# A change to a kernel

A Trainium2 kernel in raw Bass. Each change is traced through the code before it is run; then its result is given, and at the end why.

## The inputs

From the reference program:

~~~python
kernel_name = 'mk_decoder_postln_d1_seqx_r4_97d4a1'
~~~

The reference program's inputs, by name, type and shape:

~~~text
x: float32 [32, 128, 1024]
ctx_4096: float32 [32, 128, 1024]
L0_attn_wq: float32 [1024, 1024]
L0_attn_wk: float32 [256, 1024]
L0_attn_wv: float32 [256, 1024]
L0_attn_wo: float32 [1024, 1024]
L0_xattn_weight: float32 [128, 128, 3]
L0_ffn_A: float32 [8, 16, 1024]
L0_ffn_B: float32 [8, 1024, 16]
L0_ffn_Wr: float32 [8, 1024]
L0_ffn_br: float32 [8]
~~~

## The kernel

This version passes the check below. Parts that the changes do not touch are left out, as marked.

~~~python
from contextlib import ExitStack
import numpy as np
import concourse.bass as bass
from concourse import mybir
F32 = mybir.dt.float32
F32R = mybir.dt.float32r
ALU = mybir.AluOpType
ACT = mybir.ActivationFunctionType
AX = mybir.AxisListType
B, S, D = 32, 128, 1024
P = 128
KT = D // P
HEADS, KVH, DH = 32, 8, 32
NU = 2
NI = KVH // NU
NJ = HEADS // KVH
NC = NU * NJ
HALF = DH // 2
BANK = 512
KV = KVH * DH
NG = 3
SLOTS = NG * KT
R, H = 16, 8
HR = H * R
LOWW = HR + H
FFN_SCALE = float(H) * 2.0
LN_EPS = 1e-5
COS_EPS = 1e-8
MASKED = 1e30
TAPS = 3
CB = D // P
SIM_PAD = 16
SIM_TABLE = (0, 0, 1, 2, 2)
SB = 32
QB = S // SB
RUNS = [(-(-S * m // TAPS), S * (m + 1) // TAPS) for m in range(TAPS)]
EDGES = [RUNS[m][1] for m in range(TAPS - 1)]
TB = (3, 2, 1, 0)
assert [SIM_TABLE[2 * e + k] for e in range(2) for k in range(TAPS)] == \
    [(TAPS * c + k) // S for c in EDGES for k in range(TAPS)]
def after(t, per, k):
    return t * per + k
def arrivals(t, par):
    return (t - par) * (16 // 2) + 16
def wait(eng, sem, count):
    if isinstance(count, int) and count <= 0:
        return
    eng.wait_ge(sem, count)
def valid(t):
    return not isinstance(t, int) or 0 <= t < B
def at_step(t, n):
    return isinstance(t, int) and t == n
def steps(eng, step, first, last, lead, tail):
    lo, hi = first + lead, last - tail + 1
    assert lo % 2 == 0 and hi % 2 == 0
    for t in range(first, lo):
        step(t, t % 2)
    with eng.Fori(lo // 2, hi // 2) as i:
        step(i * 2, 0)
        step(i * 2 + 1, 1)
    for t in range(hi, last + 1):
        step(t, t % 2)
def later_weights(weights):
    lo = weights[:, NG * KT * BANK:2 * NG * KT * BANK]
    both = weights[:].rearrange("p (l m) -> p l m", l=2)
    rest = KT * D + D
    return (both[:, :, 0:KT * D].rearrange("p l (t n) -> p l t n", t=KT),
            both[:, :, KT * D:rest],
            lo[:, rest:rest + 2 * TAPS * P].rearrange("p (l n) -> p l n", l=2))
def build(nc, xT, x, ctx_in, wqkv, wo, wx, wa, wb, br, rope, mask, ident, out):
    ot_dram = nc.dram_tensor("ot_scratch", [B, P, D], F32, kind="Internal").ap()
    cs_dram = nc.dram_tensor("cs_scratch", [B, 2, D], F32, kind="Internal").ap()
    p_dram = nc.dram_tensor("p_scratch", [2, NU, P, QB, QB, NI, SB], F32, kind="Internal").ap()
    q_dram = nc.dram_tensor("q_scratch", [2, NU, P, NI, NJ, SB], F32, kind="Internal").ap()
    sim_dram = nc.dram_tensor("sim_scratch", [B, len(SIM_TABLE), D + SIM_PAD], F32, kind="Internal").ap()
    with ExitStack() as both:
        weights = both.enter_context(nc.sbuf_tensor("weights", [P, 2 * NG * KT * BANK], F32R))
        raw = both.enter_context(nc.sbuf_tensor("raw", [P, 2, D], F32))
        halves = both.enter_context(nc.sbuf_tensor("halves", [P, 2, 2, KT, S], F32R))
        wo_ps = [both.enter_context(nc.psum_tensor(f"wo_ps{n}", [P, BANK], F32)) for n in range(2)]
        xn0 = both.enter_context(nc.sbuf_tensor("xn0", [P, D], F32))
        handoff = (
            xn0, [both.enter_context(nc.semaphore(f"xn_in{n}")) for n in range(2)],
            [both.enter_context(nc.semaphore(f"o_in{n}")) for n in range(2)],
            both.enter_context(nc.semaphore("o_hi")),
            both.enter_context(nc.semaphore("o_lo")),
            both.enter_context(nc.semaphore("wo_done")),
            [both.enter_context(nc.semaphore(f"ot_out{n}")) for n in range(NU)],
            both.enter_context(nc.semaphore("ot_read")),
            both.enter_context(nc.semaphore("sim_made")),
            both.enter_context(nc.semaphore("sim_out")),
            (raw[:, 0, 0:D // 4], raw[:, 0, D // 4:BANK], raw[:, 0, BANK:D]))
        with ExitStack() as ctx:
            part1(nc, ctx, weights, raw, halves, wo_ps, handoff, xT, ctx_in, wqkv, wo, wx, wb,
                  rope, mask, ident, x, ot_dram, cs_dram, sim_dram, p_dram, q_dram)
        with ExitStack() as ctx:
            part2(nc, ctx, weights, raw, halves, wo_ps, handoff, x, wa, br, ident, ot_dram, sim_dram, out)
def part1(nc, ctx, weights, raw, halves, wo_ps, handoff, xT, ctx_in, wqkv, wo, wx, wb,
          rope, mask, ident, x, ot_dram, cs_dram, sim_dram, p_dram, q_dram):
    def sb(name, shape, dt=F32):
        return ctx.enter_context(nc.sbuf_tensor(name, shape, dt))
    def ps(name):
        return ctx.enter_context(nc.psum_tensor(name, [P, BANK], F32))
    def sem(name):
        return ctx.enter_context(nc.semaphore(name))
    w_sb = weights[:].rearrange("p (l g t n) -> p l g t n", l=2, g=NG, t=KT)
    xraw = raw[:].rearrange("p a (t s) -> p a t s", t=KT)
    xs = halves
    xn0, xn_in, o_in, o_hi, o_lo, wo_done, ot_out, ot_read, sim_made, sim_out, kept = handoff
    rope_t = sb("rope_t", [P, 2, 2, 1, DH])
    mask_t = sb("mask_t", [P, S])
# ... lines 112 to 127 left out
    blocks = sb("blocks", [P, NU, QB, QB, NI, SB])
    pt = sb("pt", [P, NU, NJ, QB, NI, SB])
    ot = sb("ot", [P, NU, BANK])
    ctx_t = sb("ctx_t", [P, (CB + 1) * S])
    sq = sb("sq", [P, D])
# ... lines 133 to 143 left out
    x_in = [sem("x_in0"), sem("x_in1")]
    c_in = sem("c_in")
    x_hi = sem("x_hi")
    x_lo = sem("x_lo")
    qkv_done = sem("qkv_done")
    rope_read = sem("rope_read")
    roped = sem("roped")
    k_turned = sem("k_turned")
    kt_in = sem("kt_in")
    q_turned = sem("q_turned")
    q_out = [sem(f"q_out{u}") for u in range(NU)]
    qt_in = [sem(f"qt_in{u}") for u in range(NU)]
    scored = sem("scored")
    masked = sem("masked")
    expd = sem("expd")
    inverted = sem("inverted")
    scaled = sem("scaled")
    v_in = sem("v_in")
    turned = sem("turned")
    p_out = [sem(f"p_out{u}") for u in range(NU)]
    p_in = [sem(f"p_in{u}") for u in range(NU)]
    pv_done = sem("pv_done")
    sq_done = sem("sq_done")
    nb_done = sem("nb_done")
    summed = sem("summed")
    cs_out = sem("cs_out")
    held = sem("held")
    later_in = [sem(f"later_in{n}") for n in range(3)]
    later_hi = sem("later_hi")
    later_lo = [sem("later_lo_dve"), sem("later_lo_pool")]
    cs_in = sem("cs_in")
    cs_edge = sem("cs_edge")
    root = sem("root")
    cos_step = sem("cos_step")
    LAST = B + 1
    LEAD, TAIL = 4, 4
    PERIOD = SLOTS // NC
    AHEAD = 4
    BEHIND = 2
    SCORE_AT = 5
    MOVES = 16 * QB
    SENT = 16 * 2
    STAGES = 4
    WK = 2
    GP = KT // WK
    PIECES = NG * GP
    HD = D // 2
    block = ctx.enter_context(nc.Block())
    def chunk(c):
        u, j = divmod(c, NC // NU)
        return u, TB[j], (TB[j] + 1) * SB
    def stage(n):
        u, i = divmod(n % STAGES, NI // WK)
        return blocks[:, u, i * 2:(i + 1) * 2].rearrange("p k j i q -> p k (j i q)")
    def w_piece(n, part):
        return w_sb[:, part, n // GP, (n % GP) * WK:(n % GP + 1) * WK, :]
    wo_sb, wb_sb, wx_sb = later_weights(weights)
    LATER = KT + 2
    BY_POOL = (1, 4, 8, 9)
    landing = [raw[:, 1], ctx_t[:, 0:D], sq[:]]
    def lands(n):
        return n % 3 if n < KT + 1 else 1
    def later_parts(n):
        src = landing[lands(n)]
        if n < KT:
            return [(src, wo_sb[:, 0, n], wo_sb[:, 1, n])]
        if n == KT + 1:
            return [(src, wb_sb[:, 0], wb_sb[:, 1])]
        return [(src[:, 0:TAPS * P], wx_sb[:, 0], wx_sb[:, 1])]
    def later_done(eng, n):
        by = n in BY_POOL
        wait(eng, later_lo[by], sum((m in BY_POOL) == by for m in range(n + 1)))
    QD = D // 4
    sqs, nbs, norm = nb[:, 0:QD + 1], nb[:, QD + 1:2 * QD + 1], nb[:, 2 * QD + 1:3 * QD + 2]
    own, right, ot_last = kept
    @block.sync
    def _(sp):
        def load_x(t, par):
            wait(sp, x_lo, after(t - 2, 2, 2))
            sp.dma_start(xraw[:, par], xT[t]).then_inc(x_in[par], 16)
        def load_ctx(t):
            wait(sp, sq_done, after(t - 1, 1, 1))
            wait(sp, nb_done, after(t - 1, 2, 2))
            first = ctx_in[t, 0, 0:1]
            sp.dma_start(ctx_t[:], bass.AP(tensor=first.tensor, offset=first.offset,
                                           ap=[[CB * S, P], [1, (CB + 1) * S]])).then_inc(c_in, 16)
        def move_v(t, par):
            wait(sp, pv_done, after(t - 2, NU, NU))
            wait(sp, rope_read, after(t, NG, 1))
            sp.dma_start(v_t[:, par], v_new[:]).then_inc(v_in, 16)
        def send_q(t, par, u):
            wait(sp, q_turned, after(t, NU, u + 1))
            sp.dma_start(q_dram[par, u], qb[u].rearrange("p (i j q) -> p i j q", i=NI, j=NJ)).then_inc(q_out[u], 16)
        def fetch_q(t, par, u):
            wait(sp, scored, after(t - 1, NU, u + 1))
            wait(sp, q_out[u], after(t, 16, 16))
            for i in range(NI):
                dst = qt[i * DH:(i + 1) * DH, u].rearrange("p (b n) -> p b n", b=QB)
                src = q_dram[par, u, :, i].rearrange("(b d) j q -> d b (j q)", b=QB)
                sp.dma_start(dst, src).then_inc(qt_in[u], 16)
        def send_p(a, par, u, part):
            keys, rows = ((slice(0, QB), slice(2, QB)), (slice(0, 2), slice(0, 2)))[part]
            wait(sp, turned, after(a, NC, NJ * u + 2 * part + 2))
            sp.dma_start(p_dram[par, u, :, keys, rows], blocks[:, u, keys, rows]).then_inc(p_out[u], 16)
        def fetch_p(a, par, u):
            if at_step(a, 0):
                sp.wait_ge(set_up, 2)
            wait(sp, pv_done, after(a - 1, NU, u + 1))
            wait(sp, p_out[u], after(a, SENT, SENT))
            for kb in range(QB):
                src = p_dram[par, u, :, kb, kb:].rearrange("(j k) b i q -> k j b i q", j=NJ)
                sp.dma_start(pt[kb * SB:(kb + 1) * SB, u, :, kb:], src).then_inc(p_in[u], 16)
        def load_later(n):
            if n == 0:
                wait(sp, x_lo, 2 * B)
            elif n == 1:
                wait(sp, sq_done, B)
                wait(sp, nb_done, 2 * B)
            elif n == 2:
                wait(sp, sq_done, B)
            else:
                later_done(sp, max(m for m in range(n) if lands(m) == lands(n)))
            dst, arrived = landing[lands(n)], later_in[lands(n)]
            if n < KT:
                sp.dma_start(dst, wo[:, n, :]).then_inc(arrived, 16)
            elif n == KT + 1:
                sp.dma_start(dst, wb).then_inc(arrived, 16)
            else:
                sp.dma_start(dst[:, 0:TAPS * P], wx).then_inc(arrived, 16)
        def load_o(t):
            wait(sp, x_lo, 2 * (B - 1 + t))
            if t == 1:
                later_done(sp, KT - 2)
            for u in range(NU):
                wait(sp, ot_out[u], after(t, 16, 16))
            sp.dma_start(raw[:, t], ot_dram[t]).then_inc(o_in[t], 16)
        def load_sums():
            sums = cs_dram[0, 0, 0:1]
            sp.wait_ge(cs_out, 16 * B)
            sp.wait_ge(summed, B)
            for dst, at, width in ((sqs, 0, QD + 1), (nbs, D, QD)):
                sp.dma_start(dst, bass.AP(tensor=sums.tensor, offset=sums.offset + at,
                                          ap=[[2 * D, B], [QD, 4], [1, width]])).then_inc(cs_in, 16)
        def store_zeros():
            sp.wait_ge(set_up, 1)
            for row in range(2):
                sp.dma_start(sim_dram[:, row, 0:1], zero[0:B, :],
                             allow_slow_non_contiguous=True).then_inc(sim_out, 16)
        def store_own():
            sp.wait_ge(sim_made, 1)
            sp.dma_start(sim_row(sim_dram, 2, 0), own).then_inc(sim_out, 16)
        sp.dma_start(xraw[:, 0], xT[0]).then_inc(x_in[0], 16)
        for n in range(PIECES):
            wait(sp, w_lo, n - STAGES + 1)
            sp.dma_start(stage(n), wqkv[n // GP, :, (n % GP) * WK:(n % GP + 1) * WK, :]).then_inc(w_in[n % STAGES], 16)
            if n == GP + 1:
                sp.dma_start(rope_t[:], rope).then_inc(consts_in, 16)
                sp.dma_start(mask_t[:], mask).then_inc(consts_in, 16)
                sp.dma_start(id_t[:], ident).then_inc(consts_in, 16)
        load_x(1, 1)
        load_ctx(0)
        store_zeros()
        def step(t, par):
            a, b = t - 1, t - 2
            if at_step(t, 0):
                load_x(2, 0)
                send_q(0, 0, 0)
                fetch_q(0, 0, 0)
            if valid(t + 1):
                load_ctx(t + 1)
            if at_step(t, B - 1):
                load_later(0)
                load_later(1)
                load_o(0)
            if valid(a):
                send_q(a, 1 - par, 1)
            if at_step(t, B):
                load_sums()
                load_later(5)
                load_later(6)
            if valid(b):
                send_p(b, par, 1, 1)
            if valid(a):
                fetch_q(a, 1 - par, 1)
            if valid(b):
                fetch_p(b, par, 1)
                wait(sp, ot_read, after(b, NU, 1))
                sp.dma_start(ot_dram[b, :, 0:BANK], ot[:, 0]).then_inc(ot_out[0], 16)
            if at_step(t, LAST):
                store_own()
            if at_step(t, B):
                load_later(7)
                load_later(8)
                load_o(1)
                wait(sp, q_out[1], 16 * B)
                sp.dma_start(xn0[:], x[0]).then_inc(xn_in[0], 16)
            if valid(t):
                wait(sp, sq_done, after(t, 1, 1))
                wait(sp, summed, after(t, 1, 1))
                sums = cs_dram[t, 0, 0:1]
                sp.dma_start(bass.AP(tensor=sums.tensor, offset=sums.offset, ap=[[CB, P], [D, 2], [1, CB]]),
                             csum[:]).then_inc(cs_out, 16)
                move_v(t, par)
            if at_step(t, B - 1):
                load_later(2)
            if valid(t + 2) and not at_step(t, 0):
                load_x(t + 2, par)
            if valid(a):
                send_p(a, 1 - par, 0, 0)
                send_p(a, 1 - par, 0, 1)
            if at_step(t, B - 1):
                load_later(3)
            if at_step(t, B):
                load_later(9)
            if valid(b) and not at_step(b, B - 1):
                wait(sp, ot_read, after(b, NU, 2))
                sp.dma_start(ot_dram[b, :, BANK:D], ot[:, 1]).then_inc(ot_out[1], 16)
            if at_step(t, B - 1):
                load_later(4)
            if valid(t) and not at_step(t, 0):
                send_q(t, par, 0)
            if valid(a):
                fetch_p(a, 1 - par, 0)
            if valid(t) and not at_step(t, 0):
                fetch_q(t, par, 0)
            if valid(a):
                send_p(a, 1 - par, 1, 0)
        steps(sp, step, 0, LAST, LEAD, TAIL)
        sp.wait_ge(ot_out[0], 16 * B)
        sp.wait_ge(ot_out[1], 16 * (B - 1))
    @block.tensor
    def _(pe):
        def project(t, par, g, k):
            if g == 0 and k == 0:
                wait(pe, x_lo, after(t, 2, 2))
            if k == 0:
                wait(pe, rope_read, after(t, NG, g - 1))
            if isinstance(t, int) and t == 0 and k % WK == 0:
                pe.wait_ge(w_lo, g * GP + k // WK + 1)
            for n, (xl, wl) in enumerate(((0, 0), (0, 1), (1, 0))):
                mm = pe.matmul(qkv_ps[(par + g) % 2][:], xs[:, par, xl, k], w_sb[:, wl, g, k],
                               start=(k == 0 and n == 0), stop=(k == KT - 1 and n == 2))
            if k == KT - 1:
                mm.then_inc(qkv_done, 1)
        def turn_k(t, par):
            wait(pe, roped, after(t, NG, 1))
            wait(pe, kt_in, after(t - 1, 1, 1))
            for u in range(NU):
                mm = pe.transpose(turn_ps[:, u * P:(u + 1) * P], rot1[:, par, KV + u * P:KV + (u + 1) * P], id_t[:])
            mm.then_inc(k_turned, 1)
        def score(a, par, u):
            wait(pe, qt_in[u], after(a, 16 * NI, 16 * NI))
            wait(pe, kt_in, after(a, 1, 1))
            wait(pe, masked, after(a, NC, NJ * u))
            for c in range(u * NJ, (u + 1) * NJ):
                _, tb, w = chunk(c)
                for i in range(NI):
                    rows = slice(i * DH, (i + 1) * DH)
                    mm = pe.matmul(s_ps[i][:, tb * P:tb * P + w], qt[rows, u, tb * P:(tb + 1) * P],
                                   kt[rows, par, u * P:u * P + w], start=True, stop=True,
                                   tile_position=(i * DH, 0))
            mm.then_inc(scored, 1)
        def weigh(a, par, u):
            wait(pe, p_in[u], after(a, MOVES, MOVES))
            if u == 0:
                wait(pe, v_in, after(a, 16, 16))
            wait(pe, ot_read, after(a, NU, u))
            for i in range(NI):
                g = NI * u + i
                mm = pe.matmul(pv_ps[32 * i:32 * i + 32, :].rearrange("d (j b q) -> d j b q", j=NJ, b=QB),
                               v_t[:, par, g * DH:(g + 1) * DH],
                               pt[:, u, :, :, i], start=True, stop=True,
                               tile_position=(0, 32 * i))
            mm.then_inc(pv_done, 1)
        def project_out(n, k):
            if n == 0 and k == 0:
                wait(pe, o_lo, 2)
            if n == 0:
                later_done(pe, k)
            if k == 0:
                wait(pe, rope_read, after(B - 1, NG, n + 2))
            for m, (ol, wl) in enumerate(((0, 0), (0, 1), (1, 0))):
                mm = pe.matmul(wo_ps[n][:], halves[:, 0, ol, k], wo_sb[:, wl, k, n * BANK:(n + 1) * BANK],
                               start=(k == 0 and m == 0), stop=(k == KT - 1 and m == 2))
            if k == KT - 1:
                mm.then_inc(wo_done, 1)
        def step(t, par):
            a, b = t - 1, t - 2
            if at_step(t, 0):
                for s in range(SLOTS):
                    if s == 2 * KT:
                        pe.wait_ge(consts_in, 48)
                        turn_k(0, 0)
                    project(0, 0, s // KT, s % KT)
                for k in range(AHEAD):
                    project(1, 1, 0, k)
                return
            for s in range(SLOTS):
                if valid(a):
                    if s % (NJ * PERIOD) == SCORE_AT:
                        score(a, 1 - par, s // (NJ * PERIOD))
                if valid(b):
                    if s == 9:
                        weigh(b, par, 0)
                    if s == 17:
                        weigh(b, par, 1)
                if valid(t):
                    if s == 14:
                        turn_k(t, par)
                    if not (at_step(t, 1) and s < AHEAD):
                        project(t, par, s // KT, s % KT)
                if at_step(t, B) and s % PERIOD > 0:
                    project_out(s % PERIOD - 1, s // PERIOD)
        steps(pe, step, 0, LAST, LEAD, TAIL)
    @block.vector
    def _(dve):
        def rotate(t, par, g):
            r = (par + g) % 2
            src, width = qkv_ps[r], KV if g == 0 else BANK
            tab = rope_t[:, 1 if g == 0 else 0]
            heads = width // DH
            wait(dve, qkv_done, after(t, NG, g + 1))
            wait(dve, roped, after(t, NG, g - 1))
            if g == 2:
                wait(dve, k_turned, after(t, 1, 1))
            q3 = src[:, 0:width].rearrange("p (h d) -> p h d", d=DH)
            o1 = rot1[:, r, 0:width].rearrange("p (h d) -> p h d", d=DH)
            o2 = rot2[:, r, 0:width].rearrange("p (h d) -> p h d", d=DH)
            cos = tab[:, 0, 0].unsqueeze(1).broadcast_to([P, heads, DH])
            dve.tensor_tensor(o1, q3, cos, ALU.mult)
            sin = tab[:, 1, 0].rearrange("p (z d) -> p z d", z=2).unsqueeze(1).broadcast_to([P, heads, 2, HALF])
            first = src[:, HALF:HALF + 1]
            swapped = bass.AP(tensor=first.tensor, offset=first.offset,
                              ap=[list(first.ap[0]), [DH, heads], [-HALF, 2], [1, HALF]])
            ins = dve.tensor_tensor(o2.rearrange("p h (z d) -> p h z d", z=2), swapped, sin, ALU.mult)
            if g == 0:
                wait(dve, v_in, after(t, 16, 0))
                ins = dve.tensor_copy(v_new[:], src[:, KV:2 * KV])
            ins.then_inc(rope_read, 1)
        def mask_min(a, c):
            u, tb, w = chunk(c)
            wait(dve, scored, after(a, NU, u + 1))
            wait(dve, expd, after(a, NC, c - 1))
            dve.sem_inc(held)
            for i in range(NI):
                ins = dve.tensor_tensor_reduce(sm[:, c % 2, i * P:i * P + w], s_ps[i][:, tb * P:tb * P + w],
                                               mask_t[:, P - w:P], 1.0, 3e38, ALU.add, ALU.min, smin[:, c % 2, i:i + 1])
            ins.then_inc(masked, 1)
        def invert(a, c):
            wait(dve, expd, after(a, NC, c + 1))
            wait(dve, scaled, after(a, NC, c - 1))
            dve.reciprocal(prec[:, c % 2], psum_row[:, c % 2]).then_inc(inverted, 1)
        def turn_q(t, u):
            wait(dve, roped, after(t, NG, 2 + u))
            wait(dve, q_out[u], after(t, 16, 0))
            dve.transpose(qb[u].rearrange("p (i j q) -> p i j q", i=NI, j=NJ), qn[u].rearrange("p (j i d) -> p i j d", j=NJ, i=NI)).then_inc(q_turned, 1)
        def turn_p(a, c):
            u, tb, w = chunk(c)
            wait(dve, scaled, after(a, NC, c + 1))
            if c % NJ == 0:
                wait(dve, p_out[u], after(a, SENT, 0))
            probs = pn[:, c % 2].rearrange("p (i b k) -> p b i k", i=NI, b=QB)
            dve.transpose(blocks[:, u, 0:tb + 1, tb], probs[:, 0:tb + 1]).then_inc(turned, 1)
        def low_later(n):
            dve.wait_ge(later_hi, n + 1)
            for src, hi, lo in later_parts(n):
                ins = dve.tensor_tensor(lo, src, hi.bitcast(F32), ALU.subtract)
            ins.then_inc(later_lo[0], 1)
        def sum_neighbours(t):
            wait(dve, nb_done, after(t, 2, 2))
            wait(dve, cs_out, after(t, 16, 0))
            dve.tensor_reduce(csum[:, 1], nb[:].rearrange("p (j s) -> p j s", s=S), AX.X, ALU.add).then_inc(summed, 1)
        def invert_norms():
            dve.wait_ge(root, 1)
            dve.tensor_scalar(norm, norm, COS_EPS, None, ALU.max).then_inc(cos_step, 1)
            dve.wait_ge(cos_step, 1)
            dve.reciprocal(norm, norm).then_inc(cos_step, 1)
        def cosine(m):
            value, total = ((own, sqs[:, 0:QD]), (right, nbs))[m]
            if m == 0:
                dve.wait_ge(o_lo, 2)
            dve.wait_ge(cos_step, 2 + m)
            dve.tensor_tensor(value, norm[:, 0:QD], norm[:, m:QD + m], ALU.mult).then_inc(cos_step, 1)
            dve.wait_ge(cos_step, 3 + m)
            dve.tensor_tensor(value, value, total, ALU.mult).then_inc(sim_made, 1)
        for n in range(PIECES):
            dve.wait_ge(w_hi, n + 1)
            dve.tensor_tensor(w_piece(n, 1), stage(n), w_piece(n, 0).bitcast(F32), ALU.subtract).then_inc(w_lo, 1)
            if n == 2 * GP - 1:
                dve.wait_ge(consts_in, 48)
                rotate(0, 0, 0)
            if n == PIECES - 2:
                rotate(0, 0, 1)
        def step(t, par):
            a, b = t - 1, t - 2
            if at_step(t, 0):
                dve.wait_ge(x_hi, 2)
                dve.tensor_tensor(xs[:, 1, 1], xraw[:, 1], xs[:, 1, 0].bitcast(F32), ALU.subtract).then_inc(x_lo, 2)
                turn_q(0, 0)
                return
            for p in range(NC):
                if p == 0 and valid(a):
                    rotate(a, 1 - par, 2)
                if p == 0 and valid(b):
                    invert(b, NC - 1)
                    turn_p(b, NC - 2)
                if p == 0 and valid(a):
                    turn_q(a, 1)
                if p == 0 and valid(b):
                    turn_p(b, NC - 1)
                if p == 4 and valid(t):
                    rotate(t, par, 1)
                if valid(a):
                    mask_min(a, p)
                if p == 5 and valid(t):
                    turn_q(t, 0)
                if p > 0 and valid(a):
                    invert(a, p - 1)
                if at_step(t, 1) and p == 0:
                    sum_neighbours(0)
                if p == 3 and valid(t):
                    sum_neighbours(t)
                if p >= BEHIND and valid(a):
                    turn_p(a, p - BEHIND)
                if p == 2 and valid(t):
                    rotate(t, par, 0)
                if at_step(t, B - 1) and p in (4, 7):
                    low_later((p - 4) // 3 * 2)
                if at_step(t, B) and p == 0:
                    low_later(3)
                if at_step(t, B) and p == 3:
                    dve.wait_ge(cs_in, 32)
                    edge = sqs[:, QD:QD + 1]
                    dve.tensor_scalar(edge, edge, 0.0, None, ALU.max).then_inc(cs_edge, 1)
                if at_step(t, B) and p in (3, 4, 5):
                    low_later(p + 2)
            if at_step(t, LAST):
                invert_norms()
                cosine(0)
                cosine(1)
        steps(dve, step, 0, LAST, LEAD, TAIL)
    @block.scalar
    def _(act):
        def high_x(t, par):
            wait(act, x_in[par], arrivals(t, par))
            wait(act, qkv_done, after(t - 2, NG, NG))
            nc.scalar.copy(xs[:, par, 0], xraw[:, par]).then_inc(x_hi, 1)
        def square(t):
            wait(act, c_in, after(t, 16, 16))
            wait(act, cs_out, after(t, 16, 0))
            for j in range(CB):
                cols = slice(j * S, (j + 1) * S)
                ins = nc.scalar.activation(sq[:, cols], ctx_t[:, cols], ACT.Square, accum_out=csum[:, 0, j:j + 1])
            ins.then_inc(sq_done, 1)
        def copy_k(t, par):
            wait(act, k_turned, after(t, 1, 1))
            wait(act, scored, after(t - 2, NU, NU))
            nc.scalar.copy(kt[:, par], turn_ps[:, 0:KV]).then_inc(kt_in, 1)
        def exponent(a, c):
            w = chunk(c)[2]
            wait(act, masked, after(a, NC, c + 1))
            wait(act, scaled, after(a, NC, c - 1))
            wait(act, inverted, after(a, NC, c - 1))
            for i in range(NI):
                ins = nc.scalar.activation(pexp[:, c % 2, i * P:i * P + w], sm[:, c % 2, i * P:i * P + w],
                                           ACT.Exp, bias=smin[:, c % 2, i:i + 1], scale=-1.0,
                                           accum_out=psum_row[:, c % 2, i:i + 1])
            ins.then_inc(expd, 1)
        def read_ot(a, u):
            wait(act, pv_done, after(a, NU, u + 1))
            if at_step(a, B - 1) and u == 1:
                act.wait_ge(o_lo, 2)
            else:
                wait(act, ot_out[u], after(a, 16, 0))
            nc.scalar.copy(ot_last if at_step(a, B - 1) and u == 1 else ot[:, u], pv_ps[:]).then_inc(ot_read, 1)
        def high_later(n):
            act.wait_ge(qkv_done, after(B - 1, NG, min(n // (KT // 2), 2) + 1))
            parts = later_parts(n)
            arrived = [m for m in range(n + 1) if lands(m) == lands(n)]
            act.wait_ge(later_in[lands(n)], 16 * sum(len(later_parts(m)) for m in arrived))
            for src, hi, _ in parts:
                ins = nc.scalar.copy(hi, src)
            ins.then_inc(later_hi, 1)
        high_x(0, 0)
        for n in range(PIECES):
            act.wait_ge(w_in[n % STAGES], 16 * (n // STAGES + 1))
            nc.scalar.copy(w_piece(n, 0), stage(n)).then_inc(w_hi, 1)
        def take_root():
            act.wait_ge(cs_in, 16 * 2)
            act.wait_ge(cs_edge, 1)
            nc.scalar.activation(norm, sqs, ACT.Sqrt).then_inc(root, 1)
        def high_out(t):
            act.wait_ge(o_in[t], 16)
            act.wait_ge(qkv_done, after(B - 2 + t, NG, NG))
            nc.scalar.copy(halves[:, t, 0].rearrange("p t s -> p (t s)"), raw[:, t]).then_inc(o_hi, 1)
        def step(t, par):
            a, b = t - 1, t - 2
            if at_step(t, 0):
                copy_k(0, 0)
                high_x(1, 1)
                square(0)
                return
            if valid(t):
                square(t)
            for p in range(NC):
                if p == 2 and valid(t + 1):
                    high_x(t + 1, 1 - par)
                if p == 3 and valid(b):
                    read_ot(b, 0)
                if p == 6 and valid(b):
                    read_ot(b, 1)
                if p == 6 and valid(t):
                    copy_k(t, par)
                if valid(a):
                    exponent(a, p)
                if at_step(t, B - 1):
                    if p == 2:
                        high_out(0)
                    if p in (3, 4):
                        high_later(p - 3)
                    if p in (6, 7):
                        high_later(p - 4)
                if at_step(t, B):
                    if p == 0:
                        high_later(4)
                    if p in (2, 3, 4, 5):
                        high_later(p + 3)
                    if p == 6:
                        high_out(1)
                    if p == 7:
                        high_later(9)
            if at_step(t, B):
                take_root()
        steps(act, step, 0, LAST, LEAD, TAIL)
    @block.gpsimd
    def _(pool):
        def low_x(t, par, half):
            k = slice(half * KT // 2, (half + 1) * KT // 2)
            wait(pool, x_hi, after(t, 1, 1))
            pool.tensor_tensor(xs[:, par, 1, k], xraw[:, par, k], xs[:, par, 0, k].bitcast(F32),
                               ALU.subtract).then_inc(x_lo, 1)
        def neighbour(t, half):
            lo, hi = half * HD, (half + 1) * HD
            wait(pool, c_in, after(t, 16, 16))
            wait(pool, summed, after(t - 1, 1, 1))
            pool.tensor_tensor(nb[:, lo:hi], ctx_t[:, lo:hi], ctx_t[:, lo + S:hi + S], ALU.mult).then_inc(nb_done, 1)
        def add_k(t, par):
            r = par % 2
            wait(pool, rope_read, after(t, NG, 1))
            wait(pool, k_turned, after(t - 1, 1, 1))
            pool.tensor_tensor(rot1[:, r, KV:2 * KV], rot1[:, r, 0:KV], rot2[:, r, 0:KV], ALU.add).then_inc(roped, 1)
        def add_q(t, par, u):
            r = (par + 1 + u) % 2
            wait(pool, rope_read, after(t, NG, 2 + u))
            wait(pool, q_turned, after(t - 1, NU, u + 1))
            pool.tensor_tensor(qn[u], rot1[:, r], rot2[:, r], ALU.add).then_inc(roped, 1)
        def scale(a, c):
            w = chunk(c)[2]
            wait(pool, inverted, after(a, NC, c + 1))
            wait(pool, turned, after(a, NC, c - 1))
            pool.tensor_tensor(pn[:, c % 2].rearrange("p (i s) -> p i s", i=NI)[:, :, 0:w],
                               pexp[:, c % 2].rearrange("p (i s) -> p i s", i=NI)[:, :, 0:w],
                               prec[:, c % 2].unsqueeze(2).broadcast_to([P, NI, w]), ALU.mult).then_inc(scaled, 1)
        pool.memset(zero[:], 0.0).then_inc(set_up, 1)
        pool.memset(pt[:], 0.0).then_inc(set_up, 1)
        low_x(0, 0, 0)
        low_x(0, 0, 1)
        def low_later(n):
            pool.wait_ge(later_hi, n + 1)
            for src, hi, lo in later_parts(n):
                ins = pool.tensor_tensor(lo, src, hi.bitcast(F32), ALU.subtract)
            ins.then_inc(later_lo[1], 1)
        def low_out(t, half):
            cols = slice(half * HD, (half + 1) * HD)
            pool.wait_ge(o_hi, t + 1)
            hi, lo = (halves[:, t, part].rearrange("p t s -> p (t s)")[:, cols] for part in range(2))
            pool.tensor_tensor(lo, raw[:, t, cols], hi.bitcast(F32), ALU.subtract).then_inc(o_lo, 1)
        def step(t, par):
            a, b = t - 1, t - 2
            if at_step(t, 0):
                add_k(0, 0)
                add_q(0, 0, 0)
                neighbour(0, 0)
                neighbour(0, 1)
                return
            for p in range(NC):
                if p == 3 and valid(t):
                    add_k(t, par)
                if p == 4 and valid(t):
                    add_q(t, par, 0)
                if p == 0 and valid(a):
                    add_q(a, 1 - par, 1)
                if p == 0 and valid(b):
                    scale(b, NC - 1)
                if p > 0 and valid(a):
                    scale(a, p - 1)
                if p in (2, 3) and valid(t + 1):
                    low_x(t + 1, 1 - par, p - 2)
                if at_step(t, 1) and p == 1:
                    neighbour(1, 0)
                    neighbour(1, 1)
                if p in (5, 7) and valid(t + 1):
                    neighbour(t + 1, (p - 5) // 2)
                if at_step(t, B - 1):
                    if p in (3, 4):
                        low_out(0, p - 3)
                    if p == 6:
                        low_later(1)
                if at_step(t, B) and p in (2, 5):
                    low_later(4 * (p // 3 + 1))
            if at_step(t, LAST):
                low_out(1, 0)
                low_out(1, 1)
                low_later(9)
        steps(pool, step, 0, LAST, LEAD, TAIL)
def sim_row(sim_dram, n, shift):
    row = sim_dram[0, n, 0:1]
    return bass.AP(tensor=row.tensor, offset=row.offset + shift,
                   ap=[[len(SIM_TABLE) * (D + SIM_PAD), B], [D // 4, 4], [1, D // 4]])
def part2(nc, ctx, weights, raw, halves, wo_ps, handoff, x, wa, br, ident, ot_dram, sim_dram, out):
    def sb(name, shape, dt=F32):
        return ctx.enter_context(nc.sbuf_tensor(name, shape, dt))
    def ps(name):
        return ctx.enter_context(nc.psum_tensor(name, [P, BANK], F32))
    def sem(name):
        return ctx.enter_context(nc.semaphore(name))
    wo_sb, wb_sb, wx_sb = later_weights(weights)
    wx_sb = wx_sb.rearrange("p l (k o) -> p l k o", k=TAPS)
    PB = 3
    oraw, os_t = raw, halves
    xn0, xn_in, o_in, o_hi, o_lo, wo_done, ot_out, ot_read, sim_made, sim_out, kept = handoff
    _, right, ot_last = kept
    xn = (xn0, sb("xn1", [P, D]))
    yz = sb("yz", [P, 2, D])
    y3 = sb("y3", [P, D])
    x1 = sb("x1", [P, 2, D + 2])
# ... lines 780 to 831 left out
    LAST = B + 2
    LEAD, TAIL = 6, 5
    UNITS = 2 * TAPS
    SLOTS2 = 2 * KT
    CONV_AT = (9, 11, 13, 15, 17, 20)
    FIRST_CONV_AT = (11, 13, 15, 17, 19, 20)
    LOWCHAIN = 2
    def ffn_place(t):
        return wo_ps if at_step(t, B - 2) else ffn_ps
    def conv_at(t):
        return FIRST_CONV_AT if at_step(t, 0) else CONV_AT
    block = ctx.enter_context(nc.Block())
    @block.sync
    def _(sp):
        def load_o(t, par):
            wait(sp, o_lo, after(t - 2, 2, 2))
            sp.dma_start(oraw[:, par], ot_dram[t]).then_inc(o_in[par], 16)
        def load_xn(t, par):
            wait(sp, added[0], after(t - 2, 2, 2))
            sp.dma_start(xn[par][:], x[t]).then_inc(xn_in[par], 16)
# ... lines 852 to 867 left out
        def step(t, par):
            if at_step(t, 0):
                sp.wait_ge(ot_read, NU * B)
                sp.dma_start(ot_dram[B - 1, :, BANK:D], ot_last).then_inc(ot_out[1], 16)
                sp.wait_ge(sim_out, 16 * 7)
                load_att(0, 0)
                load_att(0, 1)
                for u in range(NU):
                    sp.wait_ge(ot_out[u], 16 * B)
            if valid(t + 2):
                load_o(t + 2, par)
            if valid(t + 1):
                load_xn(t + 1, 1 - par)
            if valid(t) and not at_step(t, 0):
                load_att(t, 0)
            if valid(t - 3):
                wait(sp, normed[2], after(t - 3, 1, 1))
                sp.dma_start(out[t - 3], res[:, 1 - par]).then_inc(stored[1 - par], 16)
            if valid(t) and not at_step(t, 0):
                load_att(t, 1)
        steps(sp, step, 0, LAST, LEAD, TAIL)
        for par in range(2):
            sp.wait_ge(stored[par], 16 * B // 2)
    @block.tensor
    def _(pe):
        def project(t, par, n, k):
            if n == 0 and k == 0:
                wait(pe, o_lo, after(t, 2, 2))
            if k == 0:
                wait(pe, added[0], after(t - 1, 2, n + 1))
            for m, (ol, wl) in enumerate(((0, 0), (0, 1), (1, 0))):
                mm = pe.matmul(wo_ps[n][:], os_t[:, par, ol, k], wo_sb[:, wl, k, n * BANK:(n + 1) * BANK],
                               start=(k == 0 and m == 0), stop=(k == KT - 1 and m == 2))
            if k == KT - 1:
                mm.then_inc(wo_done, 1)
        def convolve(t, m):
            h, k = divmod(m, TAPS)
            wait(pe, prod_lo, after(t, UNITS, m + 1))
            if k == 0:
                wait(pe, added[1], after(t - 1, 2, h + 1))
            for n, (wl, xl) in enumerate(((0, 0), (1, 0), (0, 1))):
                mm = pe.matmul(conv_ps[h][:], wx_sb[:, wl, k], prods[:, m % PB, xl],
                               start=(k == 0 and n == 0), stop=(k == TAPS - 1 and n == 2))
            mm.then_inc(conv_done, 1)
        def turn_x2(t, par, n):
# ... lines 913 to 915 left out
            if at_step(t, B - 2):
                pe.wait_ge(added[0], 2 * (B - 1) + n + 1)
            else:
                last = t - 2 if at_step(t, B - 1) else t - 1
                wait(pe, added[2], after(last, 2, n + 1))
            for k in range(NJ):
                c = (n * NJ + k) * P
                mm = pe.transpose(ffn_place(t)[n][:, k * P:(k + 1) * P], x2[:, par, c:c + P], id_t[:])
            mm.then_inc(x2_turned, 1)
        def reduce_rank(t):
            wait(pe, xt_in, after(t, 2, 2))
            for k in range(KT):
                mm = pe.matmul(ffn_place(t)[0][:, 0:LOWW], xt[:, k], wa_t[:, k * LOWW:(k + 1) * LOWW],
                               start=(k == 0), stop=(k == KT - 1))
            mm.then_inc(low_done, 1)
        def turn_low(t):
            wait(pe, gated_done, after(t, 1, 1))
            pe.transpose(ffn_place(t)[1][:, 0:S], gated[:], id_t[:]).then_inc(low_turned, 1)
        def expand(t):
            wait(pe, lt_lo, after(t, 1, 1))
            for n in range(2):
                for m, (ll, wl) in enumerate(((0, 0), (0, 1), (1, 0))):
                    mm = pe.matmul(ffn_place(t)[n][:], lt[:, ll], wb_sb[:, wl, n * BANK:(n + 1) * BANK],
                                   start=(m == 0), stop=(m == 2))
                mm.then_inc(ffn_done, 1)
        def step(t, par):
            o, c, f, z = t, t - 1, t - 2, t - 3
            for s in range(SLOTS2):
# ... lines 944 to 952 left out
                if valid(f):
                    if s in (11, 12):
                        turn_x2(f, par, s - 11)
                    if s == 14:
                        reduce_rank(f)
                if valid(o) and not at_step(o, 0):
                    project(o, par, s // KT, s % KT)
        steps(pe, step, 0, B - 1, LEAD, TAIL - 3)
# ... lines 961 to 978 left out
    def _(dve):
# ... lines 980 to 982 left out
        def add(t, par, n, half):
# ... lines 984 to 990 left out
            elif n == 1:
# ... lines 992 to 994 left out
                ins = dve.tensor_tensor(dst, conv_ps[half][:], x1[:, par, 1 + half * BANK:1 + (half + 1) * BANK], ALU.add)
            else:
                wait(dve, ffn_done, after(t, 2, half + 1))
                wait(dve, normed[2], after(t - 1, 1, 1))
# ... lines 999 to 1001 left out
        def count(t, n, half):
            src = y3 if n == 2 else yz[:, n]
            dve.wait_ge(added[n], after(t, 2, half + 1))
            dve.bn_stats(stats[n][:, half], src[:, half * BANK:(half + 1) * BANK]).then_inc(counted[n], 1)
        def average(t, n):
            dve.wait_ge(counted[n], after(t, 2, 2))
            dve.sem_inc(held)
            dve.bn_aggr(mv[n][:], stats[n][:]).then_inc(averaged[n], 1)
            dve.wait_ge(averaged[n], after(t, 1, 1))
            dve.tensor_scalar(nmean[n][:], mv[n][:, 0:1], -1.0, None, ALU.mult)
            dve.tensor_scalar(var[n][:], mv[n][:, 1:2], LN_EPS, None, ALU.add).then_inc(var_done[n], 1)
        def multiply(t, par, m):
            h, k = divmod(m, TAPS)
            if k == 0:
                wait(dve, att_in[h], after(t, 64, 64))
            wait(dve, prod_lo, after(t, UNITS, m - PB + 1))
            if m == 0:
                dve.wait_ge(normed[0], after(t, 1, 1))
            dve.tensor_tensor(prod[:, m % PB], att[:, k, h * BANK:(h + 1) * BANK],
                              x1[:, par, h * BANK + k:h * BANK + k + BANK], ALU.mult).then_inc(prod_done, 1)
        def route(t):
            if at_step(t, 0):
                dve.wait_ge(consts_in, 48)
            wait(dve, low_done, after(t, 1, 1))
            dve.tensor_tensor(logit[:], ffn_place(t)[0][:, HR:LOWW], br_t[:], ALU.add).then_inc(low_step, 1)
            dve.wait_ge(low_step, after(t, LOWCHAIN, 1))
            dve.tensor_reduce(nmax[:], logit[:], AX.X, ALU.max, negate=True).then_inc(gate_in, 1)
        def gate_low(t):
            wait(dve, gate_done, after(t, 1, 1))
            dve.reciprocal(grec[:], gsum[:]).then_inc(low_step, 1)
            dve.wait_ge(low_step, after(t, LOWCHAIN, 2))
            dve.scalar_tensor_tensor(gated[:].rearrange("p (h r) -> p h r", h=H),
                                     ffn_place(t)[0][:, 0:HR].rearrange("p (h r) -> p h r", h=H), grec[:],
                                     gate[:].unsqueeze(2).broadcast_to([P, H, R]),
                                     ALU.mult, ALU.mult).then_inc(gated_done, 1)
        def low_lt(t):
            wait(dve, lt_hi, after(t, 1, 1))
            dve.tensor_tensor(lt[:, 1], ffn_place(t)[1][:, 0:S], lt[:, 0].bitcast(F32), ALU.subtract).then_inc(lt_lo, 1)
# ... lines 1040 to 1078 left out
        def finish(t):
            for half in range(2):
                add(t, t % 2, 2, half)
                count(t, 2, half)
            average(t, 2)
# ... lines 1084 to 1109 left out
    def _(act):
        def high_o(t, par):
            wait(act, o_in[par], arrivals(t, par))
            wait(act, wo_done, after(t - 2, 2, 2))
            nc.scalar.copy(os_t[:, par, 0].rearrange("p t s -> p (t s)"), oraw[:, par]).then_inc(o_hi, 1)
        def high_prod(t, m):
            wait(act, prod_done, after(t, UNITS, m + 1))
            wait(act, conv_done, after(t, UNITS, m - PB + 1))
            nc.scalar.copy(prods[:, m % PB, 0], prod[:, m % PB]).then_inc(prod_hi, 1)
        def normalise1(t, par):
            wait(act, shifted[0], after(t, 1, 1))
            nc.scalar.activation(x1[:, par, 1:D + 1], yz[:, 0], ACT.Identity, bias=shift[0][:],
                                 scale=rstd[0][:]).then_inc(normed[0], 1)
        def normalise2(t, par):
            wait(act, shifted[1], after(t, 1, 1))
            nc.scalar.activation(x2[:, par], yz[:, 1], ACT.Identity, bias=shift[1][:],
                                 scale=rstd[1][:]).then_inc(normed[1], 1)
        def copy_x2(t, n):
            wait(act, x2_turned, after(t, 2, n + 1))
            wait(act, low_done, after(t - 1, 1, 1))
            nc.scalar.copy(xt[:, n * NJ:(n + 1) * NJ].rearrange("p t s -> p (t s)"),
                           ffn_place(t)[n][:]).then_inc(xt_in, 1)
        def gates(t):
            wait(act, gate_in, after(t, 1, 1))
            wait(act, gated_done, after(t - 1, 1, 1))
            nc.scalar.activation(gate[:], logit[:], ACT.Exp, bias=nmax[:], accum_out=gsum[:]).then_inc(gate_done, 1)
        def high_lt(t):
            wait(act, low_turned, after(t, 1, 1))
            wait(act, ffn_done, after(t - 1, 2, 2))
            nc.scalar.copy(lt[:, 0], ffn_place(t)[1][:, 0:S]).then_inc(lt_hi, 1)
        def normalise3(t, par):
            wait(act, shifted[2], after(t, 1, 1))
            wait(act, stored[par], arrivals(t, par) - 16)
            nc.scalar.activation(res[:, par], y3[:], ACT.Identity, bias=shift[2][:], scale=rstd[2][:]).then_inc(normed[2], 1)
        def step(t, par):
            c, f, z = t - 1, t - 2, t - 3
            early = not at_step(t, 0) and not at_step(t, 1)
            if valid(t + 1) and early:
                high_o(t + 1, 1 - par)
# ... lines 1149 to 1193 left out
    def _(pool):
        def low_o(t, par, half):
            cols = slice(half * D // 2, (half + 1) * D // 2)
            wait(pool, o_hi, after(t, 1, 1))
            hi, lo = (os_t[:, par, part].rearrange("p t s -> p (t s)")[:, cols] for part in range(2))
            pool.tensor_tensor(lo, oraw[:, par, cols], hi.bitcast(F32), ALU.subtract).then_inc(o_lo, 1)
        def invert_root(t, n):
            wait(pool, var_done[n], after(t, 1, 1))
            wait(pool, normed[n], after(t - 1, 1, 1))
            pool.tensor_tensor(rstd[n][:], var[n][:], power[:], ALU.pow).then_inc(rstd_done[n], 1)
            pool.wait_ge(rstd_done[n], after(t, 1, 1))
            pool.tensor_tensor(shift[n][:], nmean[n][:], rstd[n][:], ALU.mult).then_inc(shifted[n], 1)
        def low_prod(t, m):
            wait(pool, prod_hi, after(t, UNITS, m + 1))
            pool.tensor_tensor(prods[:, m % PB, 1], prod[:, m % PB], prods[:, m % PB, 0].bitcast(F32),
                               ALU.subtract).then_inc(prod_lo, 1)
        pool.wait_ge(set_up, 3)
        def step(t, par):
            c, f, z = t - 1, t - 2, t - 3
            early = not at_step(t, 0) and not at_step(t, 1)
            if valid(c):
                invert_root(c, 0)
# ... lines 1216 to 1245 left out
def rope_tables():
    inv = np.float32(1.0) / np.float32(10000.0) ** (np.arange(0, DH, 2, dtype=np.float32) / np.float32(DH))
    angle = np.arange(S, dtype=np.float32)[:, None] * inv[None, :].astype(np.float32)
    cos = np.concatenate([np.cos(angle)] * 2, axis=1)
    sin = np.concatenate([-np.sin(angle), np.sin(angle)], axis=1)
    scale = np.array([-float(DH) ** -0.5, 1.0])
    tab = scale[None, :, None, None] * np.stack([cos, sin], axis=1)[:, None]
    return np.ascontiguousarray(tab.astype(np.float32).reshape(S, 2, 2, 1, DH))
def kernel(**inputs):
    import concourse.bacc as bacc
    from concourse.bass_utils import run_bass_kernel_spmd
    f = {k: np.asarray(v) for k, v in inputs.items()}
    heads = (NU, NI, NJ, DH)
    q = f["L0_attn_wq"].reshape(*heads, D).transpose(0, 2, 1, 3, 4).reshape(D, D)
    cols = np.concatenate([f["L0_attn_wk"], f["L0_attn_wv"], q]).reshape(NG, BANK, KT, P)
# ... lines 1261 to 1278 left out
    args = [nc.dram_tensor(k, v.shape, mybir.dt.from_np(v.dtype), kind="ExternalInput").ap()
            for k, v in arrays.items()]
    out = nc.dram_tensor("out", (B, S, D), F32, kind="ExternalOutput").ap()
# ... lines 1282 to 1285 left out
~~~

## The check

Each version is built for the chip and then run in the instruction-level simulator with its race detector on. The run must end, and the outputs must be finite and agree with the reference within bounds. A version can fail by a data race, a semaphore race, a deadlock, NaN or inf, wrong values, a read of memory that it has not written, or a refusal by the build. The simulator fills memory that was never written with NaN and refuses most reads of bytes that still belong to an earlier tile.

## Change 1, to the kernel above

~~~diff
--- before.py
+++ after.py
@@ -180,7 +180,7 @@
     PERIOD = SLOTS // NC
     AHEAD = 4
     BEHIND = 2
-    SCORE_AT = 5
+    SCORE_AT = 8
     MOVES = 16 * QB
     SENT = 16 * 2
     STAGES = 4
@@ -309,24 +309,25 @@
                 load_x(2, 0)
                 send_q(0, 0, 0)
                 fetch_q(0, 0, 0)
+            if valid(b):
+                send_p(b, par, 1, 1)
+            if valid(a):
+                send_q(a, 1 - par, 1)
             if valid(t + 1):
                 load_ctx(t + 1)
             if at_step(t, B - 1):
                 load_later(0)
                 load_later(1)
                 load_o(0)
-            if valid(a):
-                send_q(a, 1 - par, 1)
             if at_step(t, B):
                 load_sums()
                 load_later(5)
                 load_later(6)
             if valid(b):
-                send_p(b, par, 1, 1)
+                fetch_p(b, par, 1)
             if valid(a):
                 fetch_q(a, 1 - par, 1)
             if valid(b):
-                fetch_p(b, par, 1)
                 wait(sp, ot_read, after(b, NU, 1))
                 sp.dma_start(ot_dram[b, :, 0:BANK], ot[:, 0]).then_inc(ot_out[0], 16)
             if at_step(t, LAST):
@@ -355,9 +356,6 @@
                 load_later(3)
             if at_step(t, B):
                 load_later(9)
-            if valid(b) and not at_step(b, B - 1):
-                wait(sp, ot_read, after(b, NU, 2))
-                sp.dma_start(ot_dram[b, :, BANK:D], ot[:, 1]).then_inc(ot_out[1], 16)
             if at_step(t, B - 1):
                 load_later(4)
             if valid(t) and not at_step(t, 0):
@@ -366,6 +364,9 @@
                 fetch_p(a, 1 - par, 0)
             if valid(t) and not at_step(t, 0):
                 fetch_q(t, par, 0)
+            if valid(b) and not at_step(b, B - 1):
+                wait(sp, ot_read, after(b, NU, 2))
+                sp.dma_start(ot_dram[b, :, BANK:D], ot[:, 1]).then_inc(ot_out[1], 16)
             if valid(a):
                 send_p(a, 1 - par, 1, 0)
         steps(sp, step, 0, LAST, LEAD, TAIL)
@@ -443,12 +444,10 @@
                     if s % (NJ * PERIOD) == SCORE_AT:
                         score(a, 1 - par, s // (NJ * PERIOD))
                 if valid(b):
-                    if s == 9:
-                        weigh(b, par, 0)
-                    if s == 17:
-                        weigh(b, par, 1)
+                    if s % (NJ * PERIOD) == SCORE_AT:
+                        weigh(b, par, s // (NJ * PERIOD))
                 if valid(t):
-                    if s == 14:
+                    if s == 20:
                         turn_k(t, par)
                     if not (at_step(t, 1) and s < AHEAD):
                         project(t, par, s // KT, s % KT)
@@ -547,23 +546,27 @@
                 if p == 0 and valid(b):
                     invert(b, NC - 1)
                     turn_p(b, NC - 2)
+                    turn_p(b, NC - 1)
                 if p == 0 and valid(a):
                     turn_q(a, 1)
-                if p == 0 and valid(b):
-                    turn_p(b, NC - 1)
-                if p == 4 and valid(t):
+                if p == NJ and valid(a):
+                    invert(a, NJ - 1)
+                if p == NJ and valid(t):
                     rotate(t, par, 1)
+                if p == NJ and valid(a):
+                    turn_p(a, NJ - 2)
+                    turn_p(a, NJ - 1)
+                if p == NJ and valid(t):
+                    turn_q(t, 0)
                 if valid(a):
                     mask_min(a, p)
-                if p == 5 and valid(t):
-                    turn_q(t, 0)
-                if p > 0 and valid(a):
+                if p % NJ > 0 and valid(a):
                     invert(a, p - 1)
                 if at_step(t, 1) and p == 0:
                     sum_neighbours(0)
                 if p == 3 and valid(t):
                     sum_neighbours(t)
-                if p >= BEHIND and valid(a):
+                if p % NJ >= BEHIND and valid(a):
                     turn_p(a, p - BEHIND)
                 if p == 2 and valid(t):
                     rotate(t, par, 0)
@@ -648,9 +651,9 @@
             for p in range(NC):
                 if p == 2 and valid(t + 1):
                     high_x(t + 1, 1 - par)
-                if p == 3 and valid(b):
+                if p == 1 and valid(b):
                     read_ot(b, 0)
-                if p == 6 and valid(b):
+                if p == 5 and valid(b):
                     read_ot(b, 1)
                 if p == 6 and valid(t):
                     copy_k(t, par)
@@ -729,14 +732,14 @@
             for p in range(NC):
                 if p == 3 and valid(t):
                     add_k(t, par)
-                if p == 4 and valid(t):
-                    add_q(t, par, 0)
                 if p == 0 and valid(a):
                     add_q(a, 1 - par, 1)
                 if p == 0 and valid(b):
                     scale(b, NC - 1)
                 if p > 0 and valid(a):
                     scale(a, p - 1)
+                if p == 4 and valid(t):
+                    add_q(t, par, 0)
                 if p in (2, 3) and valid(t + 1):
                     low_x(t + 1, 1 - par, p - 2)
                 if at_step(t, 1) and p == 1:
~~~

### Trace

1. The hunks, in order.
 - `SCORE_AT` goes from 5 to 8, which moves the PE slots of `score`.
 - Sync: `send_p(b, par, 1, 1)` and `send_q(a, 1 - par, 1)` move to the head of the step, ahead of `load_ctx`, and `fetch_p(b, par, 1)` moves ahead of `fetch_q(a, 1 - par, 1)`. This touches `p_dram`, `q_dram`, `pt`, `qt`, `p_out`, `q_out`, `p_in` and `qt_in`.
 - Sync: the store of `ot[:, 1]` moves after `fetch_q(t, par, 0)`; it waits on `ot_read` and increments `ot_out[1]`.
 - PE: `weigh` moves from s = 9, 17 to the `SCORE_AT` slots, and `turn_k` from s = 14 to 20. This touches `pv_ps` and `turn_ps`.
 - DVE: `turn_p(b, 7)` moves ahead of `turn_q(a, 1)`. At p = 4, `invert(a, 3)`, `rotate(t, 1)`, `turn_p(a, 2)`, `turn_p(a, 3)` and `turn_q(t, 0)` now precede `mask_min(a, 4)`.
 - ACT: `read_ot` moves from p = 3, 6 to p = 1, 5.
 - Pool: `add_q(t, par, 0)` moves after `scale(a, 3)`.
 - No buffer or shape changes.

2. PE slots. `NJ * PERIOD` = 4 * 3 = 12, so `s % 12 == 8` gives s = 8 and s = 20, with u = 0 and 1. Each score and weigh still occurs once per step. s = 20 is below `SLOTS` = 24.

3. DVE counts. Are all `turn_p` and `invert` calls still made once, in order? `turn_p(a, 0)` is at p = 2, 1 at p = 3, 2 and 3 at the head of p = 4, 4 at p = 6, 5 at p = 7, and 6 and 7 at p = 0 of the next step. `invert` takes 0, 1, 2 at p = 1, 2, 3, then 3 at the head of p = 4, 4 to 6 at p = 5 to 7, and 7 in the next step. Each value appears once and in increasing order, so `turned` and `inverted` keep their meaning.

4. Does the p = 4 group on DVE lock with Pool?
 - `turn_p(a, 3)` needs `scaled` >= 8a+4. Pool issues `scale(a, 3)` at its p = 4, now ahead of `add_q(t, par, 0)`.
 - `scale(a, 3)` needs `inverted` >= 8a+4, which the new `invert(a, NJ - 1)` supplies first, and `turned` >= 8a+2, which `turn_p(a, 1)` at p = 3 supplies.
 - `invert(a, 3)` needs `expd` >= 8a+4. ACT reaches `exponent(a, 3)` at p = 3 after `masked` >= 8a+4, given at DVE p = 3.
 - `turn_q(t, 0)` needs `roped` >= 3t+2 from `add_q`, which needs `rotate(t, 1)`, earlier on DVE.
 The chain is acyclic.

5. Does a middle step, say t = 10 (a = 9, b = 8), lock between Sync, PE and ACT?
 - The Sync head needs `turned` >= 72 (`turn_p(8, 7)`) and `q_turned` >= 20 (`turn_q(9, 1)`). Both are at DVE p = 0 and rest on `project` of step 9.
 - PE at s = 8 needs `qt_in[0]`, `kt_in` and `p_in[0]`, all issued in step 9.
 - `read_ot(8, 0)` at ACT p = 1 needs `pv_done` >= 17, from s = 8.
 - PE at s = 20 needs `masked` >= 76 (`mask_min(9, 3)`, DVE p = 3), `p_in[1]` and `qt_in[1]` from the Sync head, and `ot_read` >= 17.
 - `turn_k(10)` needs `roped` >= 31, from Pool p = 3.
 - `move_v` needs `pv_done` >= 18, from s = 20, and nothing before s = 20 waits for that move.
 - DVE's `mask_min(9, 4)` needs `scored` >= 20, from s = 20. In this step PE has no DVE wait beyond p = 3 before that slot.
 A middle step passes.

6. Memory reuse. `turn_k` reads the `KV` part of `rot1[:, par]`. The next overwrite is by `rotate(t, 2)`, which waits `k_turned` >= t+1. `pv_ps` for u = 1 waits `ot_read` >= 2b+1. The later store of `ot[:, 1]` is closed by ACT's `wait(act, ot_out[u], after(a, 16, 0))`, and `blocks` by `p_out[u]` >= 32a at c = 0 and 4.

7. Moving `load_ctx(t + 1)` behind the two sends: its data is needed first by `neighbour(t + 1, 0)` at Pool p = 5, or by step t + 1. The sends rest only on DVE p = 0, so the delay closes no cycle.

8. The tail adds PE work. Is it compatible with the new slots? `LAST` = 33 and `TAIL` = 4, so t = 30 to 33 are Python integers, and at t = B = 32 this line runs: `if at_step(t, B) and s % PERIOD > 0: project_out(s % PERIOD - 1, s // PERIOD)`. For n = 0, `project_out` calls `later_done(pe, k)`. So PE waits for later weight k at s = 3k+1: s = 1, 4, 7, 10, 13, 16, 19, 22 for k = 0 to 7.

9. Before score 0 at s = 8, PE needs pieces 0, 1 and 2. Piece 2 comes from DVE `low_later(2)` at t = 31, p = 7 ((7-4)//3*2 = 2). Piece 1 comes from Pool at t = 31, p = 6. That slot is safe.

10. Before score 1 at s = 20, PE passes s = 19: 19 % 3 = 1, 19 // 3 = 6, so `project_out(0, 6)` and `later_done(pe, 6)`. Piece 6 is not in `BY_POOL` = (1, 4, 8, 9). Non-Pool pieces up to 6 are 0, 2, 3, 5, 6, so PE waits `later_lo[0]` >= 5.

11. Who gives the fifth increment? DVE gives 0 and 2 in step 31, 3 at step 32 p = 0, 5 at p = 3, and 6 at p = 4 by `if at_step(t, B) and p in (3, 4, 5): low_later(p + 2)`. In p = 4 that call stands after `mask_min(a, p)`, which is `mask_min(31, 4)`: c = 4 gives u = 1, and `wait(dve, scored, after(a, NU, u + 1))` needs 64.

12. `scored` reaches 64 only by `score(31, 1)`, on PE at s = 20. PE is held at s = 19 on `later_lo[0]` >= 5, having at most 4. DVE is held on `scored` >= 64, having 63. Each queue issues in order. Could anything else raise either count? `later_lo[0]` is raised only by DVE's `low_later`, and `scored` only by `score`. Neither can move.

13. Check against the old constant: with `SCORE_AT` = 5, score 1 stood at s = 17, and the last project-out before it was k = 5 at s = 16, served by `low_later(5)` at DVE p = 3, before `mask_min(31, 4)`. The margin was exactly one piece, and s = 20 crosses it.

14. Weighing: the steady loop traces clean for order and reuse. The partly left-out lines of other functions do not bear on this cycle. At t = 32 PE and DVE wait on each other on every schedule, so the forecast is a deadlock.

Verdict before the run: it deadlocks (chance of passing: 3 in 100).

### Result

The version deadlocked.

~~~text
DeadlockException: Deadlock detected!
simulate(): machine quiescent with 11 timeline(s) still parked — deadlock:
  Core 0: DVE waits for PE, PE waits for DVE.
  The program has branches, so an instruction said to be still to come may never run.
  Core 0: DVE is stuck at I-2914 (EventSemaphore, just before kernel.py:488): scored (Sem135) is 63 and must be >= 64. PE I-1817 (Matmult, kernel.py:403) would add 1, but comes 19 instructions after I-1796, where PE is stuck.
  Core 0: PE is stuck at I-1796 (Matmult, kernel.py:427): later_lo_dve (Sem156) is 4 and must be >= 5. DVE I-2920 (TensorTensor, kernel.py:509) would add 1, but comes 9 instructions after I-2914, where DVE is stuck; 1 more instruction would add to it.
  Core 0: PL is stuck at I-4188 (EventSemaphore, just before kernel.py:707): inverted (Sem138) is 252 and must be >= 253. DVE I-2930 (Reciprocal, kernel.py:494) would add 1, but comes 20 instructions after I-2914, where DVE is stuck; 3 more instructions would add to it.
  Core 0: SP is stuck at I-625 (EventSemaphore, just before kernel.py:279): later_lo_dve (Sem156) is 4 and must be >= 5. DVE I-2920 (TensorTensor, kernel.py:509) would add 1, but comes 9 instructions after I-2914, where DVE is stuck; 1 more instruction would add to it.
  Core 0: ACT is stuck at I-3701 (EventSemaphore, just before kernel.py:611): masked (Sem136) is 252 a
~~~

## Trying a fix

Steps 10 to 13 found it: DVE at `scored` 63 needs PE's `score(31, 1)`, while PE at `later_lo_dve` 4 needs piece 6. The repair must supply that fifth increment before `mask_min(31, 4)`; moving only `low_later(6)` keeps `SCORE_AT = 8`.

~~~diff
--- before.py
+++ after.py
@@ -559,4 +559,6 @@
                 if p == NJ and valid(t):
                     turn_q(t, 0)
+                if at_step(t, B) and p == NJ:
+                    low_later(6)
                 if valid(a):
                     mask_min(a, p)
@@ -579,5 +581,5 @@
                     edge = sqs[:, QD:QD + 1]
                     dve.tensor_scalar(edge, edge, 0.0, None, ALU.max).then_inc(cs_edge, 1)
-                if at_step(t, B) and p in (3, 4, 5):
+                if at_step(t, B) and p in (3, 5):
                     low_later(p + 2)
             if at_step(t, LAST):
~~~

Piece 6 then needs `high_later(6)`, which ACT issues at p = 3 after `exponent(31, 3)`, and a load that rests on piece 3. Neither needs `scored` 64. Piece 7 stays after `mask_min(31, 5)`, but PE asks for it at s = 22, past score 1. The order 0, 2, 3, 5, 6, 7 is kept, so the counts hold. The remaining risk is a race that the deadlock hid, which looks small. Chance of passing: 88 in 100.

The patched version passed the check.

The run confirms that supplying piece 6 before `mask_min(31, 4)` breaks the cycle, and no race showed behind it; the patched version was not run on a chip. The patch cures the fault and keeps every moved slot. It is not the only repair, though the try says "must": putting `score(31, 1)` ahead of PE's wait for piece 6 would break the same cycle, as the old slot did. It gives up a little freedom in step 32: `mask_min(31, 4)` now stands behind `low_later(6)`, hence behind piece 6's load and ACT's copy. The two hunks are one move. The hunks of change 1 were not tested singly.

## Why change 1 failed

The rule comes from the code: each queue's program order puts a wait ahead of the increment that the other queue needs. Before the change, score 1 at s = 17 came ahead of the wait for piece 6, so DVE could pass its mask first.

A chip would hang too (not run): the Trainium skill's page on debugging hangs lists unsatisfiable semaphore waits as a cause, and its TensorE page lets only weight loads be pulled ahead, with matmuls in program order.

The trace in hindsight. The forecast of the trace was right. Steps 10 to 12 decided it, and their counts agree with the message. Step 13 recounts correctly.

One slip: step 1 says that `rotate(t, 1)` is among the calls that "now precede `mask_min(a, 4)`". It already stood before `mask_min` at p = 4; the calls that moved ahead are `invert(a, 3)`, `turn_p(a, 2)`, `turn_p(a, 3)` and `turn_q(t, 0)`. Nothing rested on it.

The pass of the patched version, which keeps the changed steady loop as it was, supports steps 3 to 7, in the simulator only. No deciding step rested on left-out lines.

To carry over. When a slot constant in a software pipeline moves, trace the peeled last steps separately: list the extra work that only they put ahead of the moved instruction in its queue, and check that each of its waits is met by increments the other engine issues before it needs the moved instruction.
